# A change to a kernel

A Trainium2 kernel in raw Bass. Each change is traced through the code before it is run; then its result is given, and at the end why.

## The inputs

From the reference program:

~~~python
kernel_name = 'mk_seq_preln_d1_jaxref_r8_98e748'
_drawn_inputs = setup_inputs
def setup_inputs(seed: int=0):
    np.random.seed(seed)
    _w = jnp.asarray
    def _L0_attn_setup():
        import jax, jax.numpy as jnp
        import numpy as np
        FEATS = 128
        HEAD = 16
        HEAD_DIM = FEATS // HEAD
        EPS = 1e-12
        def _l2norm(t):
            n = jnp.sqrt(jnp.sum(t * t, axis=-1, keepdims=True))
            return t / jnp.maximum(n, EPS)
        key = jax.random.key(seed)
        ks = jax.random.split(key, 10)
        s = 0.02
        inp = {'x': jax.random.normal(ks[0], (4, 256, FEATS), dtype=jnp.float32), 'Wq': jax.random.normal(ks[1], (FEATS, FEATS), dtype=jnp.float32) * s, 'bq': jnp.zeros((FEATS,), dtype=jnp.float32), 'Wk': jax.random.normal(ks[2], (FEATS, FEATS), dtype=jnp.float32) * s, 'bk': jnp.zeros((FEATS,), dtype=jnp.float32), 'Wv': jax.random.normal(ks[3], (FEATS, FEATS), dtype=jnp.float32) * s, 'bv': jnp.zeros((FEATS,), dtype=jnp.float32), 'Wo': jax.random.normal(ks[4], (FEATS, FEATS), dtype=jnp.float32) * s, 'bo': jnp.zeros((FEATS,), dtype=jnp.float32), 'm': jnp.full((HEAD,), 0.5, dtype=jnp.float32)}
        return inp
    _L0_attn_in = _L0_attn_setup()
    def _L0_ffn_setup():
        import jax, jax.numpy as jnp
        import numpy as np
        B, S, H, E, K = (4, 256, 128, 8, 2)
        F = 4 * H
        key = jax.random.key(seed)
        ks = jax.random.split(key, 6)
        s_h = 1.0 / np.sqrt(H)
        s_f = 1.0 / np.sqrt(F)
        return {'x': jax.random.normal(ks[0], (B, S, H), dtype=jnp.float32), 'Wg': jax.random.uniform(ks[1], (E, H), minval=-s_h, maxval=s_h, dtype=jnp.float32), 'w1': jax.random.uniform(ks[2], (E, H, F), minval=-s_h, maxval=s_h, dtype=jnp.float32), 'b1': jax.random.uniform(ks[3], (E, F), minval=-s_h, maxval=s_h, dtype=jnp.float32), 'w2': jax.random.uniform(ks[4], (E, F, H), minval=-s_f, maxval=s_f, dtype=jnp.float32), 'b2': jax.random.uniform(ks[5], (E, H), minval=-s_f, maxval=s_f, dtype=jnp.float32)}
    _L0_ffn_in = _L0_ffn_setup()
    _d = {'L0_attn_x': _L0_attn_in['x'], 'L0_attn_Wq': _L0_attn_in['Wq'], 'L0_attn_bq': _L0_attn_in['bq'], 'L0_attn_Wk': _L0_attn_in['Wk'], 'L0_attn_bk': _L0_attn_in['bk'], 'L0_attn_Wv': _L0_attn_in['Wv'], 'L0_attn_bv': _L0_attn_in['bv'], 'L0_attn_Wo': _L0_attn_in['Wo'], 'L0_attn_bo': _L0_attn_in['bo'], 'L0_attn_m': _L0_attn_in['m'], 'L0_ffn_Wg': _L0_ffn_in['Wg'], 'L0_ffn_w1': _L0_ffn_in['w1'], 'L0_ffn_b1': _L0_ffn_in['b1'], 'L0_ffn_w2': _L0_ffn_in['w2'], 'L0_ffn_b2': _L0_ffn_in['b2']}
    _x0 = _d['L0_attn_x']
    _d['L0_attn_x'] = jax.random.normal(jax.random.fold_in(jax.random.key(seed), 1), (16, 256, 128), dtype=_x0.dtype)
    del _x0
    return _d
def setup_inputs(seed=0):
    import zlib
    import numpy as np
    out = dict(_drawn_inputs(seed))
    spreads = {'L0_attn_bq': (0.0, 0.597),
     'L0_attn_bk': (0.0, 0.298),
     'L0_attn_bv': (0.0, 0.297),
     'L0_attn_bo': (0.0, 0.1),
     'L0_attn_m': (0.5, 0.6)}
    factors = {'L0_attn_Wk': 3.393, 'L0_attn_Wv': 3.557, 'L0_ffn_b1': 8.0, 'L0_ffn_b2': 6.768}
    for name, (base, spread) in spreads.items():
        noise = np.random.default_rng([zlib.crc32(name.encode()), seed]).standard_normal(out[name].shape)
        drawn = base * np.exp(spread * noise) if base else spread * noise
        out[name] = jnp.asarray(drawn.astype(out[name].dtype))
    for name, factor in factors.items():
        out[name] = (out[name] * factor).astype(out[name].dtype)
    return out
~~~

## The kernel

This version passes the check below. Parts that the changes do not touch are left out, as marked.

~~~python
from contextlib import ExitStack
import numpy as np
import concourse.bass as bass
from concourse import mybir
P = 128
F32 = mybir.dt.float32
F32R = mybir.dt.float32r
BF16 = mybir.dt.bfloat16
I32 = mybir.dt.int32
ALU = mybir.AluOpType
ACT = mybir.ActivationFunctionType
AX = mybir.AxisListType.X
LN_EPS = 1e-5
L2_EPS = 1e-12
def moe_block(nc, x, Wq, bq, Wk, bk, Wv, bv, Wo, bo, m, Wg, w1, b1, w2, b2, out, xs, ys):
    NB, S, D = x.shape
    HEADS = m.shape[0]
    HD = D // HEADS
    E, _, F = w1.shape
    FC = F // P
    K = 2
    T = NB * S
    NT = T // P
    G = 4
    NG = NT // G
    BG = G * P // S
    TB = S // P
    R = 2
    SLOT = R * P
    REGION = T + SLOT
    ROW = D + 1
    NS = K * T // SLOT + E - 1
    ESH = (E - 1).bit_length()
    U = 8
    NR = (NS + 1) // U
    V = 11
    NREST = NS - E
    SENT_OUT = K * T
    AHEAD = 3
    EARLY = NG - 2
    SCATTERED = 16 * G * K
    assert D == P and (NS + 1) % U == 0 and U * ESH <= 24 and NG % 2 == 0 and NG >= 4 and E == NG and E == U
    x_v = x.rearrange("b (p u) f -> p b (u f)", p=P)
    out_v = out.rearrange("b (p u) f -> p b (u f)", p=P)
    ys_v = ys.rearrange("(b p u k) f -> p b (u k f)", p=P, u=TB, k=K)
    with ExitStack() as ctx:
        def sb(name, shape, dt=F32):
            return ctx.enter_context(nc.sbuf_tensor(name, shape, dt))
        def pb(name, shape, dt=F32):
            return ctx.enter_context(nc.psum_tensor(name, shape, dt))
        def sem(name):
            return ctx.enter_context(nc.semaphore(name))
        xin = sb("xin", [P, NT, D])
        x2 = sb("x2", [P, NT, D])
        w1s = sb("w1s", [P, E, F])
# ... lines 56 to 77 left out
        ones = sb("ones", [P, P], BF16)
# ... lines 79 to 123 left out
        spos = sb("spos", [P, G, K, E])
        slot = sb("slot", [P, 2, G, K], I32)
        cnt = sb("cnt", [1, E])
        cnti = sb("cnti", [1, E], I32)
        tilesi = sb("tilesi", [1, E], I32)
        tiles = sb("tiles", [1, E])
        tend = sb("tend", [1, E])
        tinc = sb("tinc", [1, E])
        esum = sb("esum", [1, NREST])
        rsum = sb("rsum", [1, NREST])
        etabf = sb("etabf", [1, NR * U])
        powers = sb("powers", [1, U])
        eshift = sb("eshift", [1, NR, U])
        epack = sb("epack", [1, NR], I32)
        least = sb("least", [1, 2])
        go = sb("go", [1, 1], I32)
        spare = xin[:].rearrange("p t d -> p (t d)")
        past = spare[0:1, 0:NREST * E].rearrange("p (s e) -> p s e", e=E)
        pinc = spare[0:1, NS * E:(NS + NREST) * E].rearrange("p (s e) -> p s e", e=E)
        dlog = spare[:, 2 * NS * E:2 * NS * E + NT * E].rearrange("p (t e) -> p t e", e=E)
        rtab = sb("rtab", [1, NREST], I32)
        etab = sb("etab", [1, NREST], I32)
        ptab = sb("ptab", [1, E], I32)
        onee = sb("onee", [1, E])
        esm = sb("esm", [P, NT])
        gate = sb("gate", [P, K, NT])
        ring = spare[:, 1024:]
        xt = [ring[:, j * R * ROW:(j + 1) * R * ROW].rearrange("p (a f) -> p a f", a=R) for j in range(V)]
        xTh = sb("xTh", [P, 2, SLOT], F32R)
        xTl = sb("xTl", [P, 2, SLOT], F32R)
        hThl = sb("hThl", [P, 2, 2, FC, SLOT], F32R)
# ... lines 155 to 160 left out
        y = [t[:, j * R * D:(j + 1) * R * D].rearrange("p (a d) -> p a d", a=R)
             for t, k in zip(spent, (2 * U * P // (R * D), U * P // (R * D))) for j in range(k)]
        assert len(y) >= V
        B = 4
        yback = w1s[:].rearrange("p e f -> p (e f)").rearrange("p (r g k d) -> p r g k d", r=B, k=K, g=G)
# ... lines 166 to 169 left out
        psQ = pb("psQ", [P, 512])
# ... lines 171 to 200 left out
        s_st = sem("s_st")
# ... lines 202 to 208 left out
        s_xn = sem("s_xn")
# ... lines 210 to 225 left out
        s_gm = sem("s_gm")
        s_psO = sem("s_psO")
        s_xb = sem("s_xb")
        s_x2 = sem("s_x2")
        s_psU = sem("s_psU")
        s_ux = sem("s_ux")
        s_u2 = sem("s_u2")
        s_u = sem("s_u")
        s_best = sem("s_best")
        s_bidx = sem("s_bidx")
        s_bf = sem("s_bf")
        s_sel = sem("s_sel")
        s_mask = sem("s_mask")
        s_msum = sem("s_msum")
        s_row = sem("s_row")
        s_free = sem("s_free")
        s_psW = sem("s_psW")
        s_b1 = sem("s_b1")
        s_stage = [sem(f"s_stage{i}") for i in range(2)]
        s_w1h = sem("s_w1h")
        s_w1l = sem("s_w1l")
        s_psPos = sem("s_psPos")
        s_seen = sem("s_seen")
        s_pos = sem("s_pos")
        s_sp = sem("s_sp")
        s_slot = sem("s_slot")
        s_scat = [sem(f"s_scat{i}") for i in range(2)]
        s_go = sem("s_go")
        s_cnt = sem("s_cnt")
        s_tb = sem("s_tb")
        s_ptab = sem("s_ptab")
# ... lines 257 to 281 left out
        block = ctx.enter_context(nc.Block())
        def after(eng, s, v):
            if not isinstance(v, int) or v > 0:
                eng.wait_ge(s, v)
        STEPS = range(-2, NG + 4)
        def group(g):
            return 0 <= g < NG
        def norm(n):
            a, b = group(n + 2), group(n - 1)
            return (0 if a else G, 2 * G if b else G, n + 3) if a or b else None
        def experts(eng, i):
            v = eng.value_load(epack[0:1, i:i + 1], min_val=0, max_val=E ** U - 1)
            return {i * U + j: (v >> (j * ESH)) & (E - 1) for j in range(U) if i * U + j < NS}
        def tiles_of(t, g):
            return t[:, bass.ds(g * G, G)]
        @block.sync
        def _(sp):
            def vector(v):
                return v.rearrange("(a f) -> a f", a=1)
# ... lines 301 to 306 left out
            sp.dma_start(wog[:, 0:D], Wo).then_inc(s_ea, 16)
            sp.dma_start(brow[0:1, 2 * D:3 * D], vector(bv)).then_inc(s_ea, 16)
            sp.dma_start(wv[:], Wv).then_inc(s_wa, 16)
            sp.dma_start(bocol[:], bo.rearrange("(f a) -> f a", a=1)).then_inc(s_bo, 16)
            sp.dma_start(bobc[:], bo.partition_broadcast(P)).then_inc(s_bo, 16)
            sp.dma_start(xin_v[:, BG:2 * BG], x_v[:, BG:2 * BG]).then_inc(s_xin[1], 16)
            sp.wait_ge(s_ea, 16 * 5)
            sp.wait_ge(s_wa, 16 * 3)
            sp.wait_ge(s_bo, 16 * 2)
            sp.dma_start(xin_v[:, 2 * BG:NB], x_v[:, 2 * BG:NB]).then_inc(s_xin[2], 16)
            sp.dma_start(b1s[:], b1.rearrange("e (c p) -> (e c) p", p=P)).then_inc(s_wb, 16)
            sp.dma_start(w1s[:], w1.rearrange("e d f -> d e f")).then_inc(s_wb, 16)
            sp.dma_start(w2s[:].rearrange("p e (c d) -> p e c d", c=FC),
                         w2.rearrange("e (c p) d -> p e c d", p=P)).then_inc(s_w2, 16)
            sp.dma_start(b2bc[:], b2.partition_broadcast(P)).then_inc(s_b2, 16)
            sp.sem_inc(s_free, 2)
            for n in range(NG - 2):
                sp.wait_ge(s_scat[n % 2], (n // 2 + 1) * (16 * G * K))
                sp.sem_inc(s_free, 1)
            sp.wait_ge(s_go, 3)
            arrived = sp.value_load(go[0:1, 0:1], min_val=(NG // 2 - 1) * SCATTERED, max_val=NG // 2 * SCATTERED)
            sp.wait_ge(s_b1, 1)
            for p in range(2):
                sp.wait_ge(s_scat[p], arrived)
            def load(s, r):
                v = s % V
                after(sp, s_back[v], 16 * R * (s // V))
                sp.dma_start(xt[v], xs[bass.ds(r, SLOT), :].rearrange("(p a) f -> p a f", a=R)).then_inc(s_xt[v], 16)
            for s in range(E):
                load(s, s * REGION)
            sp.wait_ge(s_pad, 16 * 2 * R)
            sp.wait_ge(s_ptab, 1)
            for e in range(E):
                r = sp.value_load(ptab[0:1, e:e + 1], min_val=0, max_val=E * REGION - SLOT)
                sp.dma_start(xs[bass.ds(r, SLOT), :], xs[E * REGION:E * REGION + SLOT, :]).then_inc(s_pad2, 16)
            def region_row(s):
                return sp.value_load(rtab[0:1, s - E:s - E + 1], min_val=0, max_val=E * REGION)
            def weights(s):
                e = sp.value_load(etab[0:1, s - E:s - E + 1], min_val=0, max_val=E - 1)
                sp.wait_ge(s_psH, 2 * (s - 1))
                sp.dma_start(stage_v[:, s % 2:s % 2 + 1], w1hl_v[:, bass.ds(e, 1), :, :]).then_inc(s_stage[s % 2], 16)
            sp.wait_ge(s_tab, 1)
            weights(E)
            first = [region_row(E + j) for j in range(2)]
            sp.wait_ge(s_pad2, 16 * E)
            for p in range(2):
                sp.wait_ge(s_scat[p], NG // 2 * SCATTERED)
            for s in range(E, NS):
                load(s, first[s - E] if s - E < len(first) else region_row(s))
                if s - AHEAD > E:
                    weights(s - AHEAD)
            for s in range(NS - AHEAD, NS):
                weights(s)
            for v in range(V):
                sp.wait_ge(s_back[v], 16 * R * ((NS - 1 - v) // V + 1))
            for c in range(NG):
                if c >= B:
                    sp.wait_ge(s_o, c - B + 1)
                sp.dma_start(yback[:, c % B].rearrange("p (b u) k d -> p b (u k d)", u=TB),
                             ys_v[:, c * BG:(c + 1) * BG]).then_inc(s_yb[c % B], 16)
            sp.wait_ge(s_out, 16 * NG)
        @block.gpsimd
        def _(pool):
            pool.memset(ident[:], 0.0)
            pool.memset(negmean[:], -1.0 / D)
            pool.memset(onerow[:], 1.0 / D)
            pool.memset(eps[:], LN_EPS)
            pool.memset(headmask[:], 1.0)
            pool.memset(tri[:], 1.0)
            pool.memset(padrow[:], 0.0)
            pool.memset(ones[:], 1.0)
            pool.memset(onee[:], 1.0)
            pool.memset(etabf[:], 0.0)
            for j in range(U):
                pool.memset(powers[0:1, j:j + 1], float(E ** j))
            pool.memset(seen[:], 0.0).then_inc(s_zero, 1)
            pool.wait_ge(s_zero, 1)
# ... lines 384 to 401 left out
            for c in range(3):
# ... lines 403 to 405 left out
                for q in range(t0, t0 + n, G):
                    pool.tensor_tensor(x2[:, q:q + G, :], xin[:, q:q + G, :],
                                       bobc[:].unsqueeze(1).to_broadcast([P, G, D]), ALU.add).then_inc(s_xb, 1)
            xs_bound = pool.to_reg(E * REGION - 1)
            ys_bound = pool.to_reg(K * T - 1)
            pool.wait_ge(s_pad, 16 * 2 * R)
            for g in range(NG):
# ... lines 413 to 415 left out
                for j in range(G):
                    for k in range(K):
                        pool.indirect_dma_start(
                            out=xs, out_offset=bass.IndirectOffsetOnAxis(ap=slot[:, p, j, k:k + 1], axis=0),
                            in_=row[:, p, j, k, :], in_offset=None,
                            bounds_check=xs_bound, oob_is_err=False
                        ).then_inc(s_scat[p], 16)
            for s in range(NS):
                v = s % V
# ... lines 425 to 431 left out
        def _(pe):
            def centred(dst, src, bias):
                mm = pe.matmul(dst, negmean[:], src, start=True, stop=bias is None)
                if bias is not None:
                    mm = pe.matmul(dst, onerow[:], bias, start=False, stop=True)
                return mm
            pe.wait_ge(s_zero, 2)
            pe.wait_ge(s_const, 2)
            pe.wait_ge(s_ea, 16 * 5)
            pe.transpose(psQ[:, 0:E], wgrow[:], ident[0:E, 0:E]).then_inc(s_pw, 1)
            pe.transpose(psX[:, 0:D], wog[:, 0:D], ident[:]).then_inc(s_pw, 1)
            pe.wait_ge(s_wa, 16 * 3)
            centred(psQK[:, 0:2 * D], wqk[:], brow[0:1, 0:2 * D]).then_inc(s_pw, 1)
            centred(psO[:, 0:D], wv[:], brow[0:1, 2 * D:3 * D]).then_inc(s_pw, 1)
            pe.wait_ge(s_ws, 1)
            centred(psG[:, 0:E], wgT[:], None).then_inc(s_pw, 1)
            pe.wait_ge(s_w, 3)
            pe.wait_ge(s_ws, 3)
            pe.matmul(psKV[:, 0:E], woT[:], wgT[:], start=True, stop=True)
            pe.matmul(psKV[:, E:2 * E], borep[:], wgT[:], start=True, stop=True).then_inc(s_pw, 1)
            def turn_x(g):
                if group(g):
                    after(pe, s_qT, g - 1)
                    if g == 0:
                        pe.wait_ge(s_ws, 2)
                    pe.wait_ge(s_xn, g + 1)
                    for j in range(G):
                        mm = pe.transpose(psX[:, j * P:(j + 1) * P], xn[:, g % 2, j, :], ident[:])
                    mm.then_inc(s_psX, 1)
            def project(g):
                if group(g):
                    pe.wait_ge(s_xnT, g + 1)
                    if g == 0:
                        pe.wait_ge(s_w, 3)
                    after(pe, s_qk, g)
                    for j in range(G):
                        mm = pe.matmul(psQK[:, j * 2 * D:(j + 1) * 2 * D], xnT[:, j, :], wqk[:], start=True, stop=True)
                    mm.then_inc(s_psQK, 1)
            def share_of_x(g):
                if group(g):
                    pe.wait_ge(s_xnT, g + 1)
                    after(pe, s_gm, g)
                    after(pe, s_pos, g - 1)
                    for j in range(G):
                        mm = pe.matmul(psUX[:, j, :], xnT[:, j, :], wgT[:], start=True, stop=True)
                    mm.then_inc(s_psU, 1)
            def keys_of_x(g):
                if group(g):
                    pe.wait_ge(s_qk, g + 1)
                    after(pe, s_mt, g)
                    for b in range(BG):
                        for t in range(TB):
                            mm = pe.matmul(psXK[:, b * D:(b + 1) * D], xn[:, g % 2, b * TB + t, :],
                                           qk[:, g % 2, b * TB + t, D:2 * D], start=t == 0, stop=t == TB - 1)
                    mm.then_inc(s_psXK, 1)
            def turn_q(g):
                if group(g):
                    pe.wait_ge(s_qk, g + 1)
                    after(pe, s_qT, g)
                    pe.wait_ge(s_xnT, min(g + 2, NG))
                    for j in range(G):
                        mm = pe.transpose(psX[:, j * P:(j + 1) * P], qk[:, g % 2, j, 0:D], ident[:])
                    mm.then_inc(s_psQ, 1)
            def values(g):
                if group(g):
                    pe.wait_ge(s_xk, g + 1)
                    pe.matmul(psMT, wv[:], xk[:], start=True, stop=True).then_inc(s_psMT, 1)
            def out_weights(g):
                if group(g):
                    pe.wait_ge(s_mt, g + 1)
                    pe.wait_ge(s_ux, g + 1)
                    for b in range(BG):
                        mm = pe.matmul(psGM[:, b, :], mt[:, b * D:(b + 1) * D], wog[:], start=True, stop=True)
                    mm.then_inc(s_psGM, 1)
            def attend(g):
                if group(g):
                    pe.wait_ge(s_qT, g + 1)
                    pe.wait_ge(s_gm, g + 1)
                    after(pe, s_x2, g)
                    for j in range(G):
                        mm = pe.matmul(psO4[:, j // 2, j % 2, :], qT[:, j, :], gm[:, j // TB, :], start=True, stop=True)
                    mm.then_inc(s_psO, 1)
            def places(g):
                if group(g):
                    pe.wait_ge(s_mask, g + 1)
                    after(pe, s_seen, g)
                    after(pe, s_pos, g)
                    pe.wait_ge(s_gm, min(g + 2, NG))
                    if g == EARLY:
                        pe.matmul(psCnt, ones[:, 0:1], seen[:], start=True, stop=True)
                    pe.matmul(psPos, tri[:], mask[:], start=True, stop=False)
                    for j in range(G - 1):
                        pe.matmul(psPos[:, j + 1:G, :], ones[:], mask[:, j:j + 1, :].to_broadcast([P, G - 1 - j, E]),
                                  start=False, stop=False)
                    pe.matmul(psPos, ones[:], seen[:].unsqueeze(1).to_broadcast([P, G, E]),
                              start=False, stop=True).then_inc(s_psPos, 1)
            def turn_b1():
                pe.wait_ge(s_wb, 16 * 2)
                pe.transpose(psQ[:, 0:E * FC], b1s[:], ident[0:E * FC, 0:E * FC]).then_inc(s_psW, 1)
            def count():
                pe.wait_ge(s_seen, NG)
                pe.wait_ge(s_pos, NG)
                pe.matmul(psCnt, ones[:, 0:1], seen[:], start=True, stop=True).then_inc(s_cnt, 1)
            for n in STEPS:
                if n == 2:
                    turn_b1()
                out_weights(n - 1)
                turn_x(n + 1)
                places(n - 2)
                attend(n - 1)
                share_of_x(n)
                keys_of_x(n)
                project(n + 1)
                turn_q(n)
                values(n)
            pe.wait_ge(s_x2, NG)
            pe.wait_ge(s_b1, 1)
            def turn_in(s):
                q, v = s % 2, s % V
                pe.wait_ge(s_xt[v], (s // V + 1) * 16)
                after(pe, s_xTl, s - 1)
                for a in range(R):
                    mm = pe.transpose(psXT[q][:, a * P:(a + 1) * P], xt[v][:, a, 0:D], ident[:])
                mm.then_inc(s_psXT, 1)
            def up(s):
                q = s % 2
                if s < E:
                    pe.wait_ge(s_w1l, s + 1)
                    w = w1hl[:, s]
                else:
                    pe.wait_ge(s_stage[q], 16 * ((s - E) // 2 + 1))
                    w = stage[:, q]
                pe.wait_ge(s_xTl, s + 1)
                after(pe, s_h, 2 * (s - 1))
                for c in range(FC):
                    at, to = slice(c * P, (c + 1) * P), psH[q][c // 2][:, c % 2 * SLOT:(c % 2 + 1) * SLOT]
                    pe.matmul(to, w[:, 0, at], xTh[:, q, :], start=True, stop=False)
                    pe.matmul(to, w[:, 0, at], xTl[:, q, :], start=False, stop=False)
                    mm = pe.matmul(to, w[:, 1, at], xTh[:, q, :], start=False, stop=True)
                    if c % 2:
                        mm.then_inc(s_psH, 1)
            def down(s, e):
# ... lines 574 to 576 left out
                if s == 1:
                    pe.wait_ge(s_tb, 1)
                after(pe, s_y, s - 1)
                pe.wait_ge(s_hTl, 2 * (s + 1))
                for a in range(R):
                    t, to = slice(a * P, (a + 1) * P), psY[q][:, a * 2 * D:(a + 1) * 2 * D]
                    for c in range(FC):
                        w = c * 2 * D
                        pe.matmul(to, hTh[:, q, c, t], w2hl[:, bass.ds(e, 1), w:w + 2 * D], start=c == 0, stop=False)
                    for c in range(FC):
                        w = c * 2 * D
                        mm = pe.matmul(to[:, 0:D], hTl[:, q, c, t], w2hl[:, bass.ds(e, 1), w:w + D],
                                       start=False, stop=c == FC - 1)
                mm.then_inc(s_psY, 1)
            e = {s: s for s in range(E)}
            turn_in(0)
            turn_in(1)
            up(0)
            count()
            for s in range(NS):
                if s + 2 < NS:
                    turn_in(s + 2)
                if s + 1 < NS:
                    up(s + 1)
                if s == E:
                    pe.wait_ge(s_tab, 1)
                if s % U == 0 and s >= E:
                    e.update(experts(pe, s // U))
                if s > 0:
                    down(s - 1, e[s - 1])
            down(NS - 1, e[NS - 1])
        @block.scalar
        def _(act):
            act.dma_start(mcol[:], m.rearrange("(h a) -> h a", a=1).to_broadcast([HEADS, HD])).then_inc(s_hm, 16)
            act.wait_ge(s_hm, 16)
            act.activation(mcol[:], mcol[:], ACT.Exp, scale=-1.0).then_inc(s_eb, 1)
            act.wait_ge(s_eb, 3)
            act.activation(mcol[:], mcol[:], ACT.Exp, scale=-float(np.log(S))).then_inc(s_eb, 1)
            def rows(g):
                if group(g):
                    act.wait_ge(s_free, g + 1)
                    act.wait_ge(s_shift, norm(g + 1)[2])
                    for j in range(G):
                        a = act.activation(row[:, g % 2, j, :, 0:D], tiles_of(x2, g)[:, j:j + 1, :].to_broadcast([P, K, D]),
                                           ACT.Identity, bias=shift[:, G + j:G + j + 1], scale=rstd[:, G + j:G + j + 1])
                    a.then_inc(s_row, 1)
            def turned_x(g):
                if group(g):
                    act.wait_ge(s_psX, g + 1)
                    after(act, s_psU, g)
                    act.copy(xnT[:], psX[:].rearrange("p (g t) -> p g t", g=G)).then_inc(s_xnT, 1)
            def deviation(n):
                if norm(n):
                    lo, hi, m = norm(n)
                    act.wait_ge(s_var, m)
                    act.activation(std[:, lo:hi], var[:, lo:hi], ACT.Sqrt, bias=eps[:, 0:1], scale=1.0 / D).then_inc(s_std, 1)
            def squares(g):
                if group(g):
                    act.wait_ge(s_psQK, g + 1)
                    after(act, s_n2r, g)
                    act.activation(sq[:].rearrange("p a d -> p (a d)"), psQK[:], ACT.Square).then_inc(s_sq, 1)
            def keys(g):
                if group(g):
                    act.wait_ge(s_psXK, g + 1)
                    act.copy(xk[:], psXK).then_inc(s_xk, 1)
            def normalised(g):
                if group(g):
                    act.wait_ge(s_shift, norm(g - 2)[2])
                    for j in range(G):
                        a = act.activation(xn[:, g % 2, j, :], tiles_of(xin, g)[:, j, :], ACT.Identity,
                                           bias=shift[:, j:j + 1], scale=rstd[:, j:j + 1])
                    a.then_inc(s_xn, 1)
            def turned_q(g):
                if group(g):
                    act.wait_ge(s_psQ, g + 1)
                    act.copy(qT[:], psX[:].rearrange("p (g t) -> p g t", g=G)).then_inc(s_qT, 1)
            def norms(g):
                if group(g):
                    act.wait_ge(s_n2, g + 1)
                    act.activation(nrm[:], n2[:], ACT.Sqrt).then_inc(s_nrm, 1)
            def out_weights(g):
                if group(g):
                    act.wait_ge(s_psGM, g + 1)
                    act.copy(gm[:], psGM).then_inc(s_gm, 1)
            def high_w1(e):
                if 0 <= e < E:
                    act.wait_ge(s_wb, 16 * 2)
                    act.copy(w1hl[:, e, 0, :], w1s[:, e, :]).then_inc(s_w1h, 1)
            def high_w2(e):
                if 0 <= e < E:
                    act.wait_ge(s_w2, 16)
                    act.copy(w2p[:, e, :, 0, :], w2s[:, e, :].rearrange("p (c d) -> p c d", c=FC)).then_inc(s_w2h, 1)
            for n in STEPS:
# ... lines 670 to 680 left out
                if n == -1:
                    act.wait_ge(s_zero, 2)
                    for a in range(R):
                        act.dma_start(xs[E * REGION + a * P:E * REGION + (a + 1) * P, :], padrow[:]).then_inc(s_pad, 16)
                        act.dma_start(xs[0:E * REGION, :].rearrange("(e r) f -> r e f", r=REGION)[a * P:(a + 1) * P],
                                      padrow[:].unsqueeze(1).to_broadcast([P, E, ROW])).then_inc(s_pad, 16)
                if n == NG + 1:
                    act.activation(warm[:, 1:2], eps[:], ACT.Gelu)
            def turned_in(s):
                act.wait_ge(s_psXT, s + 1)
                after(act, s_psH, 2 * (s - 1))
                act.copy(xTh[:, s % 2, :], psXT[s % 2]).then_inc(s_xTh, 1)
            def gelu(s, e):
                q = s % 2
                after(act, s_hTl, 2 * (s - 1))
                for c in range(FC):
                    if c % 2 == 0:
                        act.wait_ge(s_psH, 2 * s + c // 2 + 1)
                    a = act.activation(hT[:, q, c, :], psH[q][c // 2][:, c % 2 * SLOT:(c % 2 + 1) * SLOT], ACT.Gelu,
                                       bias=b1c[:, bass.ds(e * FC + c, 1)])
                    if c % 2:
                        a.then_inc(s_h, 1)
            def high(s):
                q = s % 2
                after(act, s_psY, s - 1)
                for i in range(2):
                    act.wait_ge(s_h, 2 * s + i + 1)
                    act.copy(hTh[:, q, 2 * i:2 * i + 2, :], hT[:, q, 2 * i:2 * i + 2, :]).then_inc(s_hTh, 1)
# ... lines 709 to 711 left out
            act.wait_ge(s_w2l, E)
            act.wait_ge(s_b1, 1)
            e = {s: s for s in range(E)}
            for s in range(NS):
# ... lines 716 to 725 left out
            for c in range(NG):
# ... lines 727 to 731 left out
                if c >= 1:
                    act.wait_ge(s_o, c)
                    act.dma_start(out_v[:, (c - 1) * BG:c * BG], x2_v[:, (c - 1) * BG:c * BG]).then_inc(s_out, 16)
            act.wait_ge(s_o, NG)
            act.dma_start(out_v[:, NB - BG:NB], x2_v[:, NB - BG:NB]).then_inc(s_out, 16)
        @block.vector
        def _(dve):
# ... lines 739 to 743 left out
            dve.wait_ge(s_eb, 1)
            dve.tensor_scalar(mcol[:], mcol[:], 1.0, None, ALU.add).then_inc(s_eb, 1)
            dve.wait_ge(s_eb, 2)
            dve.reciprocal(mcol[:], mcol[:]).then_inc(s_eb, 1)
            def weights():
                dve.wait_ge(s_pw, 1)
                dve.tensor_copy(wgT[:], psQ[:, 0:E]).then_inc(s_ws, 1)
                dve.wait_ge(s_pw, 2)
                dve.tensor_copy(woT[:], psX[:, 0:D]).then_inc(s_ws, 1)
                dve.wait_ge(s_bo, 32)
                dve.tensor_copy(borep[:], bocol[:].to_broadcast([P, P])).then_inc(s_ws, 1)
                dve.wait_ge(s_pw, 3)
                dve.tensor_tensor(wqk[:], psQK[:, 0:2 * D], wqk[:], ALU.add).then_inc(s_w, 1)
                dve.wait_ge(s_pw, 4)
                dve.tensor_tensor(wv[:], psO[:, 0:D], wv[:], ALU.add).then_inc(s_w, 1)
                dve.wait_ge(s_pw, 5)
                dve.tensor_tensor(wgT[:], psG[:, 0:E], wgT[:], ALU.add).then_inc(s_w, 1)
                dve.wait_ge(s_pw, 6)
                dve.tensor_copy(wog[:, D:D + E], psKV[:, 0:E]).then_inc(s_ws, 1)
                dve.tensor_copy(bog[:], psKV[:, E:2 * E].unsqueeze(1).to_broadcast([P, G, E])).then_inc(s_ws, 1)
                dve.wait_ge(s_eb, 4)
                dve.wait_ge(s_const, 2)
                dve.tensor_scalar(headmask[:], headmask[:], mcol[:, 0:1], None, ALU.mult).then_inc(s_cf, 1)
                dve.wait_ge(s_cf, 2)
                dve.wait_ge(s_ws, 5)
            def stats_of_x(g):
                if group(g):
                    dve.wait_ge(s_xin[min(g, 2)], 16)
                    for j in range(G):
                        b = dve.bn_stats(stats[:, j, :], tiles_of(xin, g)[:, j, :])
                    b.then_inc(s_st, 1)
            def stats_of_x2(g):
                if group(g):
                    dve.wait_ge(s_x2, g + 1)
                    for j in range(G):
                        b = dve.bn_stats(stats[:, G + j, :], tiles_of(x2, g)[:, j, :])
                    b.then_inc(s_st2, 1)
            def moments(n):
                if norm(n):
                    lo, hi, m = norm(n)
                    after(dve, s_st, min(n + 3, NG))
                    after(dve, s_st2, n)
                    dve.tensor_tensor(sv[:, lo:hi], stats[:, lo:hi, 1:3], stats[:, lo:hi, 4:6], ALU.add)
                    dve.tensor_tensor(md[:, lo:hi], stats[:, lo:hi, 1], stats[:, lo:hi, 4], ALU.subtract).then_inc(s_half, 1)
            def squared(n):
                if norm(n):
                    lo, hi, m = norm(n)
                    dve.wait_ge(s_half, 2 * m - 1)
                    dve.tensor_tensor(md[:, lo:hi], md[:, lo:hi], md[:, lo:hi], ALU.mult).then_inc(s_half, 1)
            def variance(n):
                if norm(n):
                    lo, hi, m = norm(n)
                    dve.wait_ge(s_half, 2 * m)
                    dve.scalar_tensor_tensor(out=var[:, lo:hi], in0=md[:, lo:hi], scalar=D / 4.0, in1=sv[:, lo:hi, 1],
                                             op0=ALU.mult, op1=ALU.add).then_inc(s_var, 1)
            def scale_and_shift(n):
                if norm(n):
# ... lines 801 to 803 left out
                    if group(n + 2):
                        dve.scalar_tensor_tensor(out=mms[:, 0:G], in0=sv[:, 0:G, 0], scalar=0.5, in1=std[:, 0:G],
                                                 op0=ALU.mult, op1=ALU.subtract).then_inc(s_mms, 1)
                        dve.tensor_copy(tiles_of(stdall, n + 2), std[:, 0:G])
                    dve.wait_ge(s_rstd, m)
# ... lines 809 to 817 left out
            def sums_of_squares(g):
                if group(g):
                    dve.wait_ge(s_sq, g + 1)
                    dve.tensor_reduce(n2[:], sq[:], AX, ALU.add).then_inc(s_n2r, 1)
            def bounded(g):
                if group(g):
                    dve.wait_ge(s_n2r, g + 1)
                    dve.tensor_scalar(n2[:], n2[:], L2_EPS * L2_EPS, None, ALU.max).then_inc(s_n2, 1)
            def inverse_norms(g):
                if group(g):
                    dve.wait_ge(s_nrm, g + 1)
                    dve.reciprocal(rn[:], nrm[:]).then_inc(s_rn, 1)
            def unit_qk(g):
                if group(g):
                    dve.wait_ge(s_rn, g + 1)
                    dve.tensor_tensor(qk[:, g % 2].rearrange("p g (h d) -> p (g h) d", d=HD),
                                      psQK[:].rearrange("p (a d) -> p a d", d=HD),
                                      rn[:].unsqueeze(2).to_broadcast([P, G * 2 * HEADS, HD]), ALU.mult).then_inc(s_qk, 1)
            def heads(g):
                if group(g):
                    dve.wait_ge(s_psMT, g + 1)
                    dve.tensor_tensor(mt[:].rearrange("p (b f) -> p b f", b=BG),
                                      psMT.rearrange("p (b f) -> p b f", b=BG),
                                      headmask[:].unsqueeze(1).to_broadcast([P, BG, D]), ALU.mult).then_inc(s_mt, 1)
            def share_of_x(g):
                if group(g):
                    dve.wait_ge(s_psU, g + 1)
                    dve.tensor_tensor(ux[:], psUX, tiles_of(stdall, g).unsqueeze(2).to_broadcast([P, G, E]),
                                      ALU.mult).then_inc(s_ux, 1)
            def share_and_bias(g):
                if group(g):
                    dve.wait_ge(s_ux, g + 1)
                    dve.tensor_tensor(tiles_of(uxall, g), ux[:], bog[:], ALU.add).then_inc(s_u2, 1)
            def attended(g):
                if group(g):
                    dve.wait_ge(s_psO, g + 1)
                    dve.wait_ge(s_u2, g + 1)
                    dve.tensor_tensor(u[:].rearrange("p (a b) e -> p a b e", a=2), psO4[:, :, :, D:D + E],
                                      tiles_of(uxall, g).rearrange("p (a b) e -> p a b e", a=2), ALU.add).then_inc(s_u, 1)
                    dve.wait_ge(s_xb, g + 1)
                    x2g = tiles_of(x2, g).rearrange("p (a b) d -> p a b d", a=2)
                    dve.tensor_tensor(x2g, psO4[:, :, :, 0:D], x2g, ALU.add).then_inc(s_x2, 1)
            def largest(g):
                if group(g):
                    dve.wait_ge(s_u, g + 1)
                    for j in range(G):
                        b = dve.max(best[:, j, :], u[:, j, :])
                    b.then_inc(s_best, 1)
            def where_largest(g):
                if group(g):
                    dve.wait_ge(s_best, g + 1)
                    for j in range(G):
                        b = dve.max_index(bidx[:, j, :], best[:, j, :], u[:, j, :])
                    b.then_inc(s_bidx, 1)
                    dve.tensor_copy(tiles_of(bestall, g), best[:])
            def as_float(g):
                if group(g):
                    dve.wait_ge(s_bidx, g + 1)
                    dve.tensor_copy(bidxf[:], bidx[:, :, 0:K]).then_inc(s_bf, 1)
            def chosen(g):
                if group(g):
                    dve.wait_ge(s_bf, g + 1)
                    dve.tensor_tensor(sel[:, g % 2], enum[:], bidxf[:].unsqueeze(3).to_broadcast([P, G, K, E]),
                                      ALU.is_equal).then_inc(s_sel, 1)
            def either(g):
                if group(g):
                    dve.wait_ge(s_sel, g + 1)
                    dve.tensor_tensor(mask[:], sel[:, g % 2, :, 0, :], sel[:, g % 2, :, 1, :], ALU.add).then_inc(s_mask, 1)
            def places(g):
                if group(g):
                    dve.wait_ge(s_psPos, g + 1)
                    if g == EARLY:
                        dve.tensor_reduce(least[0:1, 0:1], psCnt, AX, ALU.min).then_inc(s_go, 1)
                    dve.tensor_tensor(pos[:], psPos, regbase[:], ALU.add).then_inc(s_pos, 1)
                    dve.tensor_reduce(msum[:], mask[:].rearrange("p g e -> p e g"), AX, ALU.add).then_inc(s_msum, 1)
                    dve.wait_ge(s_pos, g + 1)
                    dve.tensor_tensor(spos[:], sel[:, g % 2], pos[:].unsqueeze(2).to_broadcast([P, G, K, E]),
                                      ALU.mult).then_inc(s_sp, 1)
                    dve.wait_ge(s_msum, g + 1)
                    dve.tensor_tensor(seen[:], seen[:], msum[:], ALU.add).then_inc(s_seen, 1)
                    dve.wait_ge(s_sp, g + 1)
                    dve.wait_ge(s_free, g + 1)
                    with nc.allow_low_precision(reason="row numbers below 2**24, summed in float32"):
                        dve.tensor_reduce(slot[:, g % 2], spos[:], AX, ALU.add)
                    dve.tensor_copy(row[:, g % 2, :, :, D:ROW].bitcast(I32).rearrange("p g k a -> p g (k a)"),
                                    dest[:, g * G:(g + 1) * G, :]).then_inc(s_slot, 1)
                    if g == EARLY:
                        dve.wait_ge(s_go, 1)
                        dve.tensor_scalar(least[0:1, 1:2], least[0:1, 0:1], float(SLOT), float(SCATTERED),
                                          ALU.is_lt, ALU.mult).then_inc(s_go, 1)
                        dve.wait_ge(s_go, 2)
                        dve.tensor_scalar(go[:], least[0:1, 1:2], float((NG // 2 - 1) * SCATTERED), None,
                                          ALU.add).then_inc(s_go, 1)
            def turned_b1():
                dve.wait_ge(s_psW, 1)
                dve.tensor_copy(b1c[:], psQ[:, 0:E * FC]).then_inc(s_b1, 1)
            def low_w1(e):
                if 0 <= e < E:
                    dve.wait_ge(s_w1h, e + 1)
                    dve.tensor_tensor(w1hl[:, e, 1, :], w1s[:, e, :], w1hl[:, e, 0, :].bitcast(F32),
                                      ALU.subtract).then_inc(s_w1l, 1)
            def low_w2(e):
                if 0 <= e < E:
                    dve.wait_ge(s_w2h, e + 1)
                    dve.tensor_tensor(w2p[:, e, :, 1, :], w2s[:, e, :].rearrange("p (c d) -> p c d", c=FC),
                                      w2p[:, e, :, 0, :].bitcast(F32), ALU.subtract).then_inc(s_w2l, 1)
            def counted():
                dve.wait_ge(s_cnt, 1)
                dve.scalar_tensor_tensor(out=ptab[:], in0=psCnt, scalar=float(SLOT), in1=regbase[0:1, 0, :],
                                         op0=ALU.max, op1=ALU.add).then_inc(s_ptab, 1)
                dve.tensor_scalar(cnti[:], psCnt, float(SLOT - 1), None, ALU.add).then_inc(s_tb, 1)
                dve.wait_ge(s_tb, 1)
                dve.tensor_scalar(tilesi[:], cnti[:], SLOT.bit_length() - 1, None, ALU.logical_shift_right).then_inc(s_tb, 1)
            def further_tiles():
                dve.wait_ge(s_tb, 2)
                dve.tensor_scalar(tiles[:], tilesi[:], -1.0, 0.0, ALU.add, ALU.max).then_inc(s_tb, 1)
                dve.wait_ge(s_tb, 3)
                dve.tensor_tensor_scan(tend[:], onee[:], tiles[:], 0.0, ALU.mult, ALU.add)
                dve.tensor_scalar(tinc[:], tiles[:], -float(SLOT), float(REGION), ALU.mult, ALU.add).then_inc(s_tb, 1)
            def experts_passed():
                dve.wait_ge(s_tb, 4)
                dve.tensor_tensor(past[:], sidx[:].unsqueeze(2).to_broadcast([1, NREST, E]),
                                  tend[:].unsqueeze(1).to_broadcast([1, NREST, E]), ALU.is_ge).then_inc(s_tb, 1)
            def passed_rows():
                dve.wait_ge(s_tb, 5)
                dve.tensor_reduce(esum[:], past[:], AX, ALU.add)
                dve.tensor_tensor(pinc[:], past[:], tinc[:].unsqueeze(1).to_broadcast([1, NREST, E]),
                                  ALU.mult).then_inc(s_tb, 1)
            def expert_digits():
                dve.wait_ge(s_tb, 6)
                dve.tensor_scalar(etabf[0:1, E:NS], esum[:], float(E - 1), None, ALU.min)
                dve.tensor_reduce(rsum[:], pinc[:], AX, ALU.add).then_inc(s_tb, 1)
            def packed():
                dve.wait_ge(s_tb, 7)
                dve.tensor_tensor(eshift[:], etabf[:].rearrange("p (i j) -> p i j", j=U),
                                  powers[:].unsqueeze(1).to_broadcast([1, NR, U]), ALU.mult)
                dve.scalar_tensor_tensor(out=rsum[:], in0=sidx[:], scalar=float(SLOT), in1=rsum[:],
                                         op0=ALU.mult, op1=ALU.add).then_inc(s_tb, 1)
                dve.wait_ge(s_tb, 8)
                with nc.allow_low_precision(reason="packed numbers below 2**24, summed in float32"):
                    dve.tensor_reduce(epack[:], eshift[:], AX, ALU.add)
                dve.tensor_scalar(etab[:], esum[:], float(E - 1), None, ALU.min)
                dve.tensor_scalar(rtab[:], rsum[:], float(SLOT), float(E * REGION), ALU.add, ALU.min).then_inc(s_tab, 1)
            def log_gates():
                dve.tensor_tensor(dlog[:], bestall[:], bestall[:, :, 0:1].to_broadcast([P, NT, E]),
                                  ALU.subtract).then_inc(s_dt, 1)
                dve.wait_ge(s_dt, 1)
                dve.tensor_tensor(dlog[:], dlog[:], rall[:].unsqueeze(2).to_broadcast([P, NT, E]),
                                  ALU.mult).then_inc(s_dlog, 1)
            for n in STEPS:
                scale_and_shift(n - 1)
# ... lines 969 to 993 left out
            def turned_in(s):
                dve.wait_ge(s_xTh, s + 1)
                dve.tensor_tensor(xTl[:, s % 2, :], psXT[s % 2], xTh[:, s % 2, :].bitcast(F32),
                                  ALU.subtract).then_inc(s_xTl, 1)
            def low(s):
                q = s % 2
                for i in range(2):
                    dve.wait_ge(s_hTh, 2 * s + i + 1)
                    dve.tensor_tensor(hTl[:, q, 2 * i:2 * i + 2, :], hT[:, q, 2 * i:2 * i + 2, :],
                                      hTh[:, q, 2 * i:2 * i + 2, :].bitcast(F32), ALU.subtract).then_inc(s_hTl, 1)
            def result(s, e):
                v = s % V
                both = psY[s % 2].rearrange("p (a d) -> p a d", a=R)
                dve.wait_ge(s_psY, s + 1)
                after(dve, s_back[v], 16 * R * (s // V))
                dve.tensor_tensor(y[v], both[:, :, D:2 * D], b2bc[:, bass.ds(e, 1), :].to_broadcast([P, R, D]),
                                  ALU.add).then_inc(s_yl, 1)
            def result_high(s):
                both = psY[s % 2].rearrange("p (a d) -> p a d", a=R)
                dve.wait_ge(s_yl, s + 1)
                dve.tensor_tensor(y[s % V], both[:, :, 0:D], y[s % V], ALU.add).then_inc(s_y, 1)
            dve.wait_ge(s_b2, 16)
            turned_in(0)
            turned_in(1)
            e = {s: s for s in range(E)}
            for s in range(NS):
                if s + 2 < NS:
                    turned_in(s + 2)
                if s >= 2:
                    result_high(s - 2)
                low(s)
                if s > 0:
                    if (s - 1) % U == 0 and s > E:
                        e.update(experts(dve, (s - 1) // U))
                    result(s - 1, e[s - 1])
                if s == 0:
                    counted()
                    further_tiles()
                if s == 1:
                    experts_passed()
                    passed_rows()
                if s == 2:
                    expert_digits()
                    packed()
                    dve.wait_ge(s_tab, 1)
                if s == E + 1:
                    log_gates()
            result_high(NS - 2)
            result(NS - 1, e[NS - 1])
            result_high(NS - 1)
            dve.wait_ge(s_elog, 1)
            dve.tensor_reduce(esm[:], dlog[:], AX, ALU.add).then_inc(s_gt, 1)
            dve.wait_ge(s_gt, 1)
            dve.reciprocal(gate[:, 0, :], esm[:]).then_inc(s_gt, 1)
            dve.wait_ge(s_gt, 2)
            dve.tensor_tensor(gate[:, 1, :], dlog[:, :, 1], gate[:, 0, :], ALU.mult).then_inc(s_gate, 1)
            for c in range(NG):
                dve.wait_ge(s_yb[c % B], (c // B + 1) * 16)
                for j in range(G):
# ... lines 1053 to 1061 left out
NAMES = ["x", "Wq", "bq", "Wk", "bk", "Wv", "bv", "Wo", "bo", "m"]
FFN = ["Wg", "w1", "b1", "w2", "b2"]
def kernel(**inputs):
# ... lines 1065 to 1068 left out
    for name in [f"L0_attn_{n}" for n in NAMES] + [f"L0_ffn_{n}" for n in FFN]:
        a = np.ascontiguousarray(inputs[name])
        arrays[f"in_{name}"] = a
        args.append(nc.dram_tensor(f"in_{name}", a.shape, mybir.dt.from_np(a.dtype), kind="ExternalInput").ap())
    nb, s, d = inputs["L0_attn_x"].shape
    e = inputs["L0_ffn_w1"].shape[0]
    args.append(nc.dram_tensor("out", (nb, s, d), F32, kind="ExternalOutput").ap())
    args.append(nc.dram_tensor("xs", (e * (nb * s + 2 * P) + 2 * P, d + 1), F32).ap())
    args.append(nc.dram_tensor("ys", (2 * nb * s, d), F32).ap())
# ... lines 1078 to 1081 left out
~~~

## The check

Each version is built for the chip and then run in the instruction-level simulator with its race detector on. The run must end, and the outputs must be finite and agree with the reference within bounds. A version can fail by a data race, a semaphore race, a deadlock, NaN or inf, wrong values, a read of memory that it has not written, or a refusal by the build. The simulator fills memory that was never written with NaN and refuses most reads of bytes that still belong to an earlier tile. The race detector takes semaphore waits and drains, with what follows from them, as order. Queue order serves between TensorE's matmuls and transposes, except in the row-tile case below; on another engine it does not order a compute instruction's write after an earlier compute instruction's read, whatever the distance. It also counts as data races, when nothing orders them, two engines on one PSUM bank and 32-partition quadrant, reads included; two matmuls from different row tiles of one tiling mode into one bank and quadrant; and two Pool instructions in which different Q7 cores both read or both write the same 16 partitions, the cores being counted from each operand's start partition. A wait on an engine's compute instruction covers its earlier compute instructions. Most reads of SBUF or PSUM bytes last written under another tensor's name are refused, padding included.

## Change 1, to the kernel above

~~~diff
--- before.py
+++ after.py
@@ -37,7 +37,7 @@
     NREST = NS - E
     SENT_OUT = K * T
     AHEAD = 3
-    EARLY = NG - 2
+    EARLY = NG - 3
     SCATTERED = 16 * G * K
     assert D == P and (NS + 1) % U == 0 and U * ESH <= 24 and NG % 2 == 0 and NG >= 4 and E == NG and E == U
     x_v = x.rearrange("b (p u) f -> p b (u f)", p=P)
@@ -136,7 +136,7 @@
         eshift = sb("eshift", [1, NR, U])
         epack = sb("epack", [1, NR], I32)
         least = sb("least", [1, 2])
-        go = sb("go", [1, 1], I32)
+        go = sb("go", [1, 2], I32)
         spare = xin[:].rearrange("p t d -> p (t d)")
         past = spare[0:1, 0:NREST * E].rearrange("p (s e) -> p s e", e=E)
         pinc = spare[0:1, NS * E:(NS + NREST) * E].rearrange("p (s e) -> p s e", e=E)
@@ -238,7 +238,6 @@
         s_mask = sem("s_mask")
         s_msum = sem("s_msum")
         s_row = sem("s_row")
-        s_free = sem("s_free")
         s_psW = sem("s_psW")
         s_b1 = sem("s_b1")
         s_stage = [sem(f"s_stage{i}") for i in range(2)]
@@ -319,15 +318,16 @@
             sp.dma_start(w2s[:].rearrange("p e (c d) -> p e c d", c=FC),
                          w2.rearrange("e (c p) d -> p e c d", p=P)).then_inc(s_w2, 16)
             sp.dma_start(b2bc[:], b2.partition_broadcast(P)).then_inc(s_b2, 16)
-            sp.sem_inc(s_free, 2)
-            for n in range(NG - 2):
-                sp.wait_ge(s_scat[n % 2], (n // 2 + 1) * (16 * G * K))
-                sp.sem_inc(s_free, 1)
-            sp.wait_ge(s_go, 3)
-            arrived = sp.value_load(go[0:1, 0:1], min_val=(NG // 2 - 1) * SCATTERED, max_val=NG // 2 * SCATTERED)
-            sp.wait_ge(s_b1, 1)
             for p in range(2):
-                sp.wait_ge(s_scat[p], arrived)
+                sp.wait_ge(s_scat[p], (EARLY + 1 - p) // 2 * SCATTERED)
+            sp.wait_ge(s_go, 4)
+            arrived = [sp.value_load(go[0:1, p:p + 1], min_val=(EARLY + 1 - p) // 2 * SCATTERED, max_val=NG // 2 * SCATTERED)
+                       for p in range(2)]
+            sp.wait_ge(s_xb, NG)
+            sp.wait_ge(s_st, NG)
+            sp.wait_ge(s_xn, NG)
+            for p in range(2):
+                sp.wait_ge(s_scat[p], arrived[p])
             def load(s, r):
                 v = s % V
                 after(sp, s_back[v], 16 * R * (s // V))
@@ -346,17 +346,16 @@
                 sp.wait_ge(s_psH, 2 * (s - 1))
                 sp.dma_start(stage_v[:, s % 2:s % 2 + 1], w1hl_v[:, bass.ds(e, 1), :, :]).then_inc(s_stage[s % 2], 16)
             sp.wait_ge(s_tab, 1)
-            weights(E)
-            first = [region_row(E + j) for j in range(2)]
+            first = [region_row(E + j) for j in range(AHEAD)]
             sp.wait_ge(s_pad2, 16 * E)
             for p in range(2):
                 sp.wait_ge(s_scat[p], NG // 2 * SCATTERED)
+            for j in range(AHEAD):
+                load(E + j, first[j])
             for s in range(E, NS):
-                load(s, first[s - E] if s - E < len(first) else region_row(s))
-                if s - AHEAD > E:
-                    weights(s - AHEAD)
-            for s in range(NS - AHEAD, NS):
                 weights(s)
+                if s + AHEAD < NS:
+                    load(s + AHEAD, region_row(s + AHEAD))
             for v in range(V):
                 sp.wait_ge(s_back[v], 16 * R * ((NS - 1 - v) // V + 1))
             for c in range(NG):
@@ -532,12 +531,20 @@
                 pe.wait_ge(s_seen, NG)
                 pe.wait_ge(s_pos, NG)
                 pe.matmul(psCnt, ones[:, 0:1], seen[:], start=True, stop=True).then_inc(s_cnt, 1)
+            def warm_up():
+                pe.wait_ge(s_b1, 1)
+                for _ in range(12):
+                    pe.matmul(psQ[:], ones[:], ones[:].unsqueeze(1).to_broadcast([P, G, P]), start=True, stop=True)
             for n in STEPS:
                 if n == 2:
                     turn_b1()
                 out_weights(n - 1)
                 turn_x(n + 1)
+                if n - 2 == NG - 1:
+                    warm_up()
                 places(n - 2)
+                if n - 2 == NG - 1:
+                    count()
                 attend(n - 1)
                 share_of_x(n)
                 keys_of_x(n)
@@ -592,7 +599,6 @@
             turn_in(0)
             turn_in(1)
             up(0)
-            count()
             for s in range(NS):
                 if s + 2 < NS:
                     turn_in(s + 2)
@@ -614,7 +620,7 @@
             act.activation(mcol[:], mcol[:], ACT.Exp, scale=-float(np.log(S))).then_inc(s_eb, 1)
             def rows(g):
                 if group(g):
-                    act.wait_ge(s_free, g + 1)
+                    after(act, s_scat[g % 2], g // 2 * SCATTERED)
                     act.wait_ge(s_shift, norm(g + 1)[2])
                     for j in range(G):
                         a = act.activation(row[:, g % 2, j, :, 0:D], tiles_of(x2, g)[:, j:j + 1, :].to_broadcast([P, K, D]),
@@ -896,7 +902,7 @@
                     dve.wait_ge(s_msum, g + 1)
                     dve.tensor_tensor(seen[:], seen[:], msum[:], ALU.add).then_inc(s_seen, 1)
                     dve.wait_ge(s_sp, g + 1)
-                    dve.wait_ge(s_free, g + 1)
+                    after(dve, s_scat[g % 2], g // 2 * SCATTERED)
                     with nc.allow_low_precision(reason="row numbers below 2**24, summed in float32"):
                         dve.tensor_reduce(slot[:, g % 2], spos[:], AX, ALU.add)
                     dve.tensor_copy(row[:, g % 2, :, :, D:ROW].bitcast(I32).rearrange("p g k a -> p g (k a)"),
@@ -906,8 +912,10 @@
                         dve.tensor_scalar(least[0:1, 1:2], least[0:1, 0:1], float(SLOT), float(SCATTERED),
                                           ALU.is_lt, ALU.mult).then_inc(s_go, 1)
                         dve.wait_ge(s_go, 2)
-                        dve.tensor_scalar(go[:], least[0:1, 1:2], float((NG // 2 - 1) * SCATTERED), None,
-                                          ALU.add).then_inc(s_go, 1)
+                        for p in range(2):
+                            landed = (EARLY + 1 - p) // 2
+                            dve.tensor_scalar(go[0:1, p:p + 1], least[0:1, 1:2], float(NG // 2 - landed),
+                                              float(landed * SCATTERED), ALU.mult, ALU.add).then_inc(s_go, 1)
             def turned_b1():
                 dve.wait_ge(s_psW, 1)
                 dve.tensor_copy(b1c[:], psQ[:, 0:E * FC]).then_inc(s_b1, 1)
@@ -1012,6 +1020,7 @@
                 both = psY[s % 2].rearrange("p (a d) -> p a d", a=R)
                 dve.wait_ge(s_yl, s + 1)
                 dve.tensor_tensor(y[s % V], both[:, :, 0:D], y[s % V], ALU.add).then_inc(s_y, 1)
+            counted()
             dve.wait_ge(s_b2, 16)
             turned_in(0)
             turned_in(1)
@@ -1027,7 +1036,6 @@
                         e.update(experts(dve, (s - 1) // U))
                     result(s - 1, e[s - 1])
                 if s == 0:
-                    counted()
                     further_tiles()
                 if s == 1:
                     experts_passed()
~~~

### Trace

1. Hunks, in order.
- `EARLY` 6 → 5 (NT = 32, NG = 8, E = 8, SCATTERED = 128, NS = 39, V = 11).
- `go` becomes [1, 2].
- `s_free` removed.
- SP: relay loop replaced by direct `s_scat` waits, `s_go` 4, two `value_load`s, waits on `s_xb`, `s_st`, `s_xn`; the `s_b1` wait is removed.
- SP: loads of `xt` and `weights` reordered.
- PE: `warm_up` writes `psQ`; `count()` (`psCnt`, `s_cnt`) moves into step n = 9.
- PE: old `count()` removed.
- ACT `rows` and DVE `places` wait on `s_scat[g % 2]` directly.
- DVE writes two `go` words.
- DVE `counted()` (`ptab`, `cnti`, `tilesi`, `s_ptab`, `s_tb`) moves ahead of `turned_in(0)`.

2. Values of `go`. p = 0: landed = 6 // 2 = 3; p = 1: landed = 5 // 2 = 2. `least[1]` is 0 or 128, so go[0] is 384 or 512 and go[1] is 256 or 512, inside the `value_load` bounds. `s_go` counts reduce (1), `least[1]` (2), two writes (3, 4); `sp.wait_ge(s_go, 4)` matches and covers both words. `psCnt` in `places(5)` sums `seen` after `s_seen` ≥ 5, so groups 0 to 4. Even groups 0, 2, 4 give 384; odd groups 1, 3 give 256. The landed counts match the counted groups.

3. Direct waits of ACT and DVE. Each group adds 8 × 16 = 128 to `s_scat[g % 2]`. g = 2 waits 128 on p = 0, g = 5 waits 256 on p = 1, g = 7 waits 384 on p = 1. Can scatter g itself help fill that count? It reads `row` and `slot` that `rows(g)` and `places(g)` write after this very wait. Pool's waits (lines 413 to 415) are left out; `s_row` and `s_slot` are incremented by those writers. With those as gates the count is the full total issued, so it is unambiguous.

4. SP's first new waits: `sp.wait_ge(s_scat[0], 384)` and `sp.wait_ge(s_scat[1], 256)`. Are they ordered before the increments of the next scatter on the same semaphore? The old chain was:
- `sp.wait_ge(s_scat[n % 2], (n // 2 + 1) * 128)`, then `sp.sem_inc(s_free, 1)`;
- `act.wait_ge(s_free, g + 1)` and `dve.wait_ge(s_free, g + 1)`, then scatter g.

For n = 3, SP waited for `s_scat[1]` ≥ 256 and raised `s_free` to 6, which released group 5. For n = 4 it waited 384 on p = 0 and released group 6. SP's wait therefore preceded the next group's increments. After the change nothing downstream waits on SP: group 5's scatter depends only on ACT's and DVE's own waits for 256. SP first waits for 384 on p = 0, which needs group 4, and only then checks p = 1 against 256; group 5's DMAs may already be incrementing it.

5. Can group 5's increments stand in for group 3's? The Trainium skill's page "DMA: Bandwidth & Descriptors" warns that two DMAs in flight on one semaphore can fill each other's count. Here group 5's scatter is issued only after `after(dve, s_scat[1], 256)` has passed, and at that moment only groups 1 and 3 have been issued on p = 1. So the value first reaches 256 through exactly groups 1 and 3, and every increment of group 5 follows that moment. Likewise group 6 follows DVE's wait for 384 on p = 0. The set of increments that meets SP's threshold is unique. What remains is that the later increments are not ordered with SP's own wait; a `wait_ge` on a rising count is not undone by them. Whether the detector takes ACT's and DVE's waits as the boundary, the Trainium skill does not say; by the check's wording, different increments cannot meet this wait.

6. Second waits, `arrived[p]`: 384/256 repeat step 5; 512 is the final total of each semaphore. With the early values, `load(s, s * REGION)` reads rows 0 to 255 of each region while groups 5 to 7 scatter. `least` ≥ SLOT means every expert has 256 rows from groups 0 to 4, so later rows land at offset 256 or beyond. With 5 × 512 × 2 = 5120 assignments over 8 experts either branch can occur, and both are disjoint or waited for. The pad writes of those rows precede the scatters by `pool.wait_ge(s_pad, 16 * 2 * R)`.

7. `xt` aliases `xin` through `ring = spare[:, 1024:]`: xt[0..7] span columns 1024 to 1024 + 8 × 258 = 3088, tiles 8 to 24. Printed readers of `xin`: Pool's bias add (`s_xb`, one per G tiles, 8), `stats_of_x` (`s_st`, 8), `normalised` (`s_xn`, 8). All three are waited at NG. xt[8..10] reach 3862 and come later on SP. The removed `s_b1` wait guarded `b1s` and `psQ`, which SP's loads do not touch; `yback` over `w1s` follows the `s_back` waits. Closed by the three new waits.

8. `warm_up`. Output `psQ[:]` is 512 fp32, one bank; `ones` is bf16 [128, 128], written by Pool before `s_zero`, and the moving operand is 4 × 128 = 512 columns with a zero step. Earlier DVE reads of `psQ`: `wgT` and `turned_b1`; `pe.wait_ge(s_b1, 1)` covers the latter and DVE's earlier instructions. Do views of `psQ` exist? Lines 171 to 200, which define `psCnt`, `psPos`, `psMT` and others, are left out. At n = 9, `out_weights(8)` and `turn_x(10)` are empty, and each warm-up matmul has `start=True, stop=True`, with no PE group open. `places(7)` restarts `psPos` with `start=True`. A DVE read of a view in that bank during `places(6)` is the unseen risk; no printed line shows one.

9. `count()` at n = 9 follows `places(7)` and waits `s_seen` ≥ 8 and `s_pos` ≥ 8. DVE `places(7)` needs `s_psPos` 8, issued just before, so no cycle arises. The DVE read of `psCnt` at group 5 precedes those increments. Later PE steps are empty apart from `pe.wait_ge(s_x2, NG)` and `pe.wait_ge(s_b1, 1)`.

10. `counted()` reads `psCnt` on DVE after `s_cnt`, while PE may run `turn_in(0)` into `psXT[0]` and ACT may read it. Previously `count()` came after `turn_in(0)`, `turn_in(1)`, `up(0)`, and `counted()` ran beside `turn_in(2)` and `up(1)`. A collision needs a shared bank with `psXT` or `psH`; those definitions are left out. `down` keeps `if s == 1: pe.wait_ge(s_tb, 1)`, which guards `psY[1]`; `s_tb` reaches 1 inside `counted()`, now earlier, so that guard holds. `s_tb` counts keep their order: 1, 2, then `further_tiles`.

11. SP reordering. Loads 8, 9, 10 use slots 8, 9, 10 with no `s_back` wait (s // V = 0), after `s_pad2` and both 512 waits. `weights(8)` waits `s_psH` ≥ 14 (`up(6)`), then `load(11)` waits `s_back[0]` ≥ 32. PE trip s runs `turn_in(s + 2)` before `up(s + 1)`. `weights(s)` needs `up(s - 2)`, in trip s − 3, behind `turn_in(s - 1)`, whose load was issued at SP trip s − 4. `load(s + 3)` needs the return of tile s − 8, already behind `up(s - 2)`. Last trip: `load(38)` at s = 35, `weights(38)` at the end. `s_stage` counts are unchanged: `up(8)` waits 16, `up(38)` waits 256. No cycle; `stage[:, s % 2]` is released by `s_psH` ≥ 2(s − 1).

12. Weighing. No printed line gives a certain fault. Possible ones, ranked: a semaphore complaint at SP's 256/384 waits (step 5), then a bank conflict through unseen views (steps 8, 10). The riskiest new access is the earlier load into `xt` over `xin` and out of `xs`, closed by the `s_xb`, `s_st`, `s_xn` waits and `sp.wait_ge(s_scat[p], arrived[p])`. The version is expected to pass.

Verdict before the run: it passes the check (chance of passing: 62 in 100).

### Result

The version passed the check. It also gave the right result on a Trainium2 chip.

## Why change 1 passed

A near version failed with a data race:

~~~text
RaceCondition: Single-core race (core 0)
WRITE(xin) without proper synchronization with prior op READ(xin) which is Pool instruction #40, but this WRITE is only synchronized with Pool instructions through #39. The current op is SDMA packets on HWDGE queue of SP (qSPDynamicHW) engines 0,1,2,3,4,5,6,7,8,9,10,11,12,13,14,15 (#24 on engine 0).
Prior Instruction I-1279 :  PL TensorTensor out=[dt.float32@x2_set+3072:[[4096, 128], [1, 512]]] in=[dt.float32@xin_set+3072:[[4096, 128], [1, 512]], dt.float32@bobc_set:[[128, 128], [0, 4], [1, 128]]] op=AluOpType.add  update:S[s_xb]++1
[cut]
~~~

From that version to this one:

~~~diff
--- before.py
+++ after.py
@@ -324,5 +324,7 @@
             arrived = [sp.value_load(go[0:1, p:p + 1], min_val=(EARLY + 1 - p) // 2 * SCATTERED, max_val=NG // 2 * SCATTERED)
                        for p in range(2)]
-            sp.wait_ge(s_b1, 1)
+            sp.wait_ge(s_xb, NG)
+            sp.wait_ge(s_st, NG)
+            sp.wait_ge(s_xn, NG)
             for p in range(2):
                 sp.wait_ge(s_scat[p], arrived[p])
~~~

The most exposed place is SP's first eight loads, because `xt` lies in `ring = spare[:, 1024:]`, which is `xin` itself. `xt[7]` spans columns 1024 + 7 × 258 = 2830 to 3088. The near version's message names Pool's I-1279, the bias add reading `xin_set+3072` for 512 columns (group 6), against an SP DMA writing `xin`. That DMA is likely `load(7, …)`, the only one of the eight that passes column 3072.

The rule comes from the check and the message: a write after another engine's read needs a semaphore chain.

In the original kernel the chain was indirect. `s_go` came from DVE `places(6)`, which follows `attended(6)` and its `dve.wait_ge(s_xb, g + 1)`, value 7. With `EARLY = NG - 3`, `s_go` comes from `places(5)`, and through it the printed lines guarantee only `s_xb` ≥ 6. Pool's code issues the scatters after all its adds, but the message shows that SP's waits on `s_scat` did not cover this add. That is one add short, which fits "through #39" against #40. The near version's `sp.wait_ge(s_b1, 1)` did not cover that add.

`sp.wait_ge(s_xb, NG)` closes this pair. The `s_st` and `s_xn` waits cover the DVE and ACT readers of `xin`; no run of a version lacking only those two is shown. The chip run of this version gave the right result.

The trace in hindsight. Step 7 decided it: the span to 3088 and the three waits are right, though it did not link them to the earlier `EARLY`.

Step 10 is false in "`counted()` ran beside `turn_in(2)`". Trip 0 ran `turned_in(2)` first, waiting for `s_xTh` ≥ 3, so `turn_in(2)` had finished.

Steps 3 and 5 rested on Pool's left-out waits. Step 7's count of 8 for `s_xb` and its remark on `b1s` rested on left-out lines. Steps 8 and 10 rested on unseen PSUM views, and "guards `psY[1]`" was a guess. Step 11's "already behind `up(s - 2)`" is shown only for the computed result of tile s − 8; the increments of `s_back`, which mark its return, are in left-out lines.

The pass settles, for the checker, the doubt over SP's 256 and 384 waits and both bank doubts.

To carry over. When a change moves the signal that releases a DMA into an aliased buffer to an earlier group, compute the columns the DMA overwrites. Then check that the last reader of those columns on each engine is still covered by a wait, since the old cover may have come indirectly through the moved signal.
